# A change to a kernel

A Trainium2 kernel in raw Bass. Each change is traced through the code before it is run; then its result is given, and at the end why.

## The kernel

This version passes the check below. Parts that the changes do not touch are left out, as marked.

~~~python
from contextlib import ExitStack
import concourse.bass as bass
from concourse import mybir
from concourse.alu_op_type import AluOpType as ALU
F32 = mybir.dt.float32
F32R = mybir.dt.float32r
BF16 = mybir.dt.bfloat16
U32 = mybir.dt.uint32
ACT = mybir.ActivationFunctionType
AX_X = mybir.AxisListType.X
P = 128
T = 256
C = 128
H = 16
D = C // H
HEAD_ROWS = 4 * D
HEADS_IN_TILE = 3
SHIFT = HEADS_IN_TILE * HEAD_ROWS
ROWS = SHIFT + 2
HALF = H // 2
TILES = 3
GROUP = 4
GROUPS = H // GROUP
VW = 2 * D
EPS = 1e-5
NEG = -1.0e37
DMA = 16
LEAD = 5
def join_stats(nc, dve, stats, joined, mean, var_eps, joined_1, joined_2, eps_done, n):
# ... lines 30 to 37 left out
    nc.vector.tensor_tensor(var_eps[:, :], joined[:, :, 3], joined[:, :, 4], ALU.add).then_inc(eps_done, 1)
def known(eng, count):
    if not isinstance(count, int):
        eng.lower_val(count)
    return count
def attention(nc, x, ctx_t, g_x, w, x1, scratch):
    B = x.shape[0]
    TC = ctx_t.shape[2]
    CK = ctx_t.shape[1]
    NCH = -(-TC // P)
    TAIL = TC - (NCH - 1) * P
    STEPS = NCH + 2
    BSTEPS = STEPS * GROUPS
    NFULL = TC // 512
    REST = TC - NFULL * 512
    REST_W = REST + REST % 2
    SCALE = float(D) ** -0.5
    assert BSTEPS % 2 == 0 and BSTEPS % 3 == 0 and GROUP * REST_W <= 512
    UNITS = [("cross", qt, i, kc) for qt in range(2) for i in range(GROUP) for kc in range(NFULL)]
    UNITS += [("cross_rest", qt, 0, 0) for qt in range(2)]
    UNITS += [("self_first", 0, 0, 0), ("self_second", 1, 0, 0), ("self_second", 1, 2, 0)]
    NU = len(UNITS)
    def units_at(pos):
        return range(NU * pos // STEPS, NU * (pos + 1) // STEPS)
    def target(j):
        s, pos = divmod(j + LEAD, STEPS)
        ahead, g = divmod(1 + s, GROUPS)
        return ahead, g, pos
    def in_half(g, i):
        h8 = GROUP * (g % 2) + i
        return g // 2, h8, h8 // HEADS_IN_TILE, h8 % HEADS_IN_TILE
    qs, kself_s, kx_s, ys = scratch["q"], scratch["kself"], scratch["kx"], scratch["y"]
    Wq, Wk, Wv, Wcq, Wp = w["Wq"], w["Wk"], w["Wv"], w["Wcq"], w["Wp"]
    with ExitStack() as ctx:
        def sb(name, shape, dt=F32):
            return ctx.enter_context(nc.sbuf_tensor(name, shape, dt))
        def psum(name, shape):
            return ctx.enter_context(nc.psum_tensor(name, shape, F32))
        def sem(name):
            return ctx.enter_context(nc.semaphore(name))
# ... lines 78 to 83 left out
        ident_b = sb("ident_b", [P, P], BF16)
        mask_q = sb("mask_q", [P, 2, T], BF16)
        mask_k = sb("mask_k", [P, 2, T], BF16)
        minus_half = sb("minus_half", [P, 2])
        kx = [sb(f"kx{i}", [ROWS, TILES, TC], F32R) for i in range(2)]
        kself = [sb(f"kself{i}", [ROWS, TILES, T], F32R) for i in range(2)]
        qx = [sb(f"qx{i}", [ROWS, HALF, T], F32R) for i in range(2)]
        qself = [sb(f"qself{i}", [ROWS, HALF, T], F32R) for i in range(2)]
        v_all = sb("v_all", [P, STEPS, C])
        v_half = [sb(f"v_half{i}", [P, STEPS, HALF, VW]) for i in range(2)]
# ... lines 94 to 101 left out
        max_s = sb("max_s", [P, GROUP, 2])
# ... lines 103 to 105 left out
        probs = sb("probs", [P, 3, GROUP * T])
# ... lines 107 to 109 left out
        y_sum = sb("y_sum", [P, T])
        att = sb("att", [P, 2, C])
        x_new = sb("x_new", [P, 2, C])
        ps_s = psum("ps_s", [P, 2, GROUP * T])
        ps_a = psum("ps_a", [P, 2, 512])
        ps_m = psum("ps_m", [P, 512])
        ps_y = psum("ps_y", [P, 2, T])
        consts_in = sem("consts_in")
        zeroed = sem("zeroed")
        ones_set = sem("ones_set")
        masks_zero = sem("masks_zero")
# ... lines 121 to 149 left out
        unit_reduced = sem("unit_reduced")
# ... lines 151 to 156 left out
        scores_ready = sem("scores_ready")
        exp_done = sem("exp_done")
# ... lines 159 to 170 left out
        HALF_DMAS = 3 + 2 + 2 * HEADS_IN_TILE
        NCK = -(-TC // 512)
        NCV = -(-NCH // 4)
        N_CONST = 12
        J_LN, J_XN, J_XT, J_QK, J_CQ, J_REC, J_OUT = 2, 3, 4, 6, 8, 4, 12
        J_CK = [14, 16, 18, 20][:NCK]
        J_CV = [22, 24, 27, 29][:NCV]
        J_V = 31
        J_SHIFT = [STEPS * g + 10 for g in range(GROUPS)]
        block = ctx.enter_context(nc.Block())
        @block.sync
        def _(sp):
            def load_x(c):
                sp.wait_ge(zeroed, 1)
                if not (isinstance(c, int) and c == 0):
                    sp.wait_ge(xn_done, c)
                sp.dma_start(x_in[:, :, :], x[c, :, :].rearrange("(t p) c -> p t c", p=P)).then_inc(x_loaded, DMA)
                sp.wait_ge(zeroed, 1)
                if not (isinstance(c, int) and c == 0):
                    sp.wait_ge(cv_ps, c * NCV)
                sp.dma_start(ctx_in[:, :], ctx_t[c, :, :]).then_inc(ctx_loaded, DMA)
            def store_q_parts(c):
                sp.wait_ge(zeroed, 1)
                sp.wait_ge(qk_lo, c + 1)
                for a in range(2):
                    for b in range(2):
                        sp.dma_start(qs[c, 0, :, a, b, :, :], parts[:, 0, a, :].bitcast(F32)).then_inc(qk_stored, DMA)
                        sp.dma_start(kself_s[c, :, a, b, :, :], parts[:, 1, b, :].bitcast(F32)).then_inc(qk_stored, DMA)
                sp.wait_ge(zeroed, 1)
                sp.wait_ge(cq_lo, c + 1)
                for a in range(2):
                    for b in range(2):
                        sp.dma_start(qs[c, 1, :, a, b, :, :], parts[:, 2, a, :].bitcast(F32)).then_inc(qk_stored, DMA)
            def store_k_parts(c):
                sp.wait_ge(zeroed, 1)
                sp.wait_ge(ck_lo, (c + 1) * NCK)
                for a in range(2):
                    for b in range(2):
                        sp.dma_start(kx_s[c, :, a, b, :, :], ck_parts[:, b, :].bitcast(F32)).then_inc(kx_stored, DMA)
            def load_half(c, half):
                q_rows, k_rows = known(sp, (c + 1) * 12 * DMA), known(sp, (c + 1) * 4 * DMA)
                read = known(sp, (c - 1) * BSTEPS + (half + 1) * (BSTEPS // 2))
                sp.wait_ge(zeroed, 1)
                sp.wait_ge(qk_stored, q_rows)
                sp.wait_ge(kx_stored, k_rows)
                if not (isinstance(c, int) and c == 0):
                    sp.wait_ge(scores_ready, read)
                h0 = half * HALF
                kxr = kx_s[c, h0:h0 + HALF].rearrange("h a b d n -> (h a b d) n")
                ksr = kself_s[c, h0:h0 + HALF].rearrange("h a b d n -> (h a b d) n")
                for g in range(TILES):
                    r0, r1 = g * SHIFT, min((g + 1) * SHIFT, HALF * HEAD_ROWS)
                    sp.dma_start(kx[half][0:r1 - r0, g, :].bitcast(F32), kxr[r0:r1, :]).then_inc(half_in[half], DMA)
                sp.dma_start(kself[half][0:SHIFT, 0:2, :].bitcast(F32),
                             ksr[0:2 * SHIFT, :].rearrange("(g r) n -> r g n", g=2)).then_inc(half_in[half], DMA)
                sp.dma_start(kself[half][0:HALF * HEAD_ROWS - 2 * SHIFT, 2, :].bitcast(F32),
                             ksr[2 * SHIFT:, :]).then_inc(half_in[half], DMA)
                for st, dst in enumerate((qself[half], qx[half])):
                    src = qs[c, st, h0:h0 + HALF].rearrange("h a b d n -> (a b d) h n")
                    for q in range(HEADS_IN_TILE):
                        sp.dma_start(dst[q * HEAD_ROWS:(q + 1) * HEAD_ROWS, q:HALF:HEADS_IN_TILE, :].bitcast(F32),
                                     src[:, q:HALF:HEADS_IN_TILE, :]).then_inc(half_in[half], DMA)
            def store_shift(s, g):
                sp.wait_ge(shift_t_done, s + 1)
# ... lines 235 to 240 left out
                                     shift_t[r:r + n, :].bitcast(F32)).then_inc(shift_in, DMA)
            def store_y(b, g):
                copied = known(sp, GROUPS * b + g + 1)
                sp.wait_ge(zeroed, 1)
                sp.wait_ge(y_copied, copied)
                for i in range(GROUP):
                    sp.dma_start(ys[b, :, GROUP * g + i, :, :].rearrange("s r q -> r s q"),
                                 y_raw[32 * i:32 * i + VW, g % 2, :, :]).then_inc(y_stored[g % 2], DMA)
            def load_y(b):
                stored = known(sp, (b + 1) * (GROUPS // 2) * GROUP * DMA)
                sp.wait_ge(zeroed, 1)
                for even_odd in y_stored:
                    sp.wait_ge(even_odd, stored)
                for st in range(2):
# ... lines 255 to 257 left out
                                     ).then_inc(y_loaded, DMA)
                sp.dma_start(x_res[:, :, :], x[b, :, :].rearrange("(t p) c -> p t c", p=P)).then_inc(xres_loaded, DMA)
            def store_x1(b):
                sp.wait_ge(zeroed, 1)
                sp.wait_ge(x1_done, b + 1)
                sp.dma_start(x1[b, :, :].rearrange("(t p) c -> p t c", p=P), x_new[:, :, :]).then_inc(x1_stored, DMA)
            def element(b, first, last):
                if not last:
                    load_x(b + 1)
                if not first:
                    load_half(b, 1)
                    store_y(b - 1, GROUPS - 1)
                    load_y(b - 1)
                if not last:
                    store_q_parts(b + 1)
                store_shift(GROUPS * b + 1, 1)
                if not first:
                    store_x1(b - 1)
                store_y(b, 0)
                if not last:
                    store_k_parts(b + 1)
                store_shift(GROUPS * b + 2, 2)
                store_y(b, 1)
                if not last:
                    load_half(b + 1, 0)
                store_shift(GROUPS * b + 3, 3)
                store_y(b, 2)
                if not last:
                    store_shift(GROUPS * b + 4, 0)
            for dst, src in ((wq_sb, Wq), (wk_sb, Wk), (wcq_sb, Wcq), (wv_sb, Wv), (wp_sb, Wp),
                             (wck_sb, w["Wck"]), (wcv_sb, w["Wcv"])):
                sp.dma_start(dst[:, :], src).then_inc(consts_in, DMA)
            sp.dma_start(bias_sb[:, :], w["qk_bias"]).then_inc(consts_in, DMA)
            for st, n in enumerate(("bcv", "bv")):
                sp.dma_start(v_bias[:, st, :], w[n].rearrange("(a n) -> a n", a=1).broadcast_to([P, C])).then_inc(consts_in, DMA)
            sp.dma_start(bp_row[:, :], w["bp"].rearrange("(a n) -> a n", a=1).broadcast_to([P, C])).then_inc(consts_in, DMA)
            sp.dma_start(gate_in[:, :], g_x.rearrange("(a n) -> a n", a=1).broadcast_to([P, 1])).then_inc(consts_in, DMA)
            load_x(0)
            store_q_parts(0)
            store_k_parts(0)
            sp.wait_ge(zeroed, 1)
            sp.wait_ge(ones_set, 1)
            load_half(0, 0)
            load_half(0, 1)
# ... lines 302 to 309 left out
            sp.wait_ge(x1_stored, B * DMA)
        @block.tensor
        def _(pe):
            def scores(b, j):
                g, t = divmod(j, STEPS)
                if not (isinstance(b, int) and BSTEPS * b + j < 2):
                    pe.wait_ge(exp_done, BSTEPS * b + j - 1)
                if t == 0:
                    pe.wait_ge(shift_in, (GROUPS * b + g + 1) * 4 * DMA)
                out = ps_s[:, j % 2, :]
                if t < NCH:
                    n = P if t < NCH - 1 else TAIL
                    for i in range(GROUP):
                        half, h8, tile, _ = in_half(g, i)
                        mm = pe.matmul(out[0:n, i * T:(i + 1) * T], kx[half][:, tile, t * P:t * P + n],
                                       qx[half][:, h8, :], start=True, stop=True)
                elif t == NCH:
                    for pair in range(2):
                        pe.matmul(out[:, pair * 512:(pair + 1) * 512], ident_b[:, :],
                                  mask_k[:, 0:1, :].broadcast_to([P, 2, T]), start=True, stop=False)
                        for i in (2 * pair, 2 * pair + 1):
                            half, h8, tile, _ = in_half(g, i)
                            mm = pe.matmul(out[:, i * T:(i + 1) * T], kself[half][:, tile, 0:P],
                                           qself[half][:, h8, :], start=False, stop=(i % 2 == 1))
                else:
                    pe.matmul(out[:, 0:GROUP * P], ident_b[:, :],
                              mask_k[:, 1:2, P:T].broadcast_to([P, GROUP, P]), start=True, stop=False)
                    for i in range(GROUP):
                        half, h8, tile, _ = in_half(g, i)
                        mm = pe.matmul(out[:, i * P:(i + 1) * P], kself[half][:, tile, P:T],
                                       qself[half][:, h8, P:T], start=False, stop=(i == GROUP - 1))
                mm.then_inc(scores_ready, 1)
            def unit(b, g, u):
                number = NU * (GROUPS * b + g) + u
                if not (isinstance(b, int) and number < 2):
                    pe.wait_ge(unit_reduced, number - 1)
                kind, qt, i0, kc = UNITS[u]
                out = ps_a[:, (g + u) % 2, :]
                q = slice(qt * P, (qt + 1) * P)
                if kind == "cross":
                    half, h8, tile, _ = in_half(g, i0)
                    mm = pe.matmul(out, qx[half][0:SHIFT, h8, q], kx[half][0:SHIFT, tile, kc * 512:(kc + 1) * 512],
                                   start=True, stop=True)
                elif kind == "cross_rest":
                    for i in range(GROUP):
                        half, h8, tile, _ = in_half(g, i)
                        mm = pe.matmul(out[:, i * REST_W:(i + 1) * REST_W], qx[half][0:SHIFT, h8, q],
                                       kx[half][0:SHIFT, tile, TC - REST_W:TC], start=True, stop=True)
                elif kind == "self_first":
                    pe.matmul(out, ident_b[:, :], mask_q[:, 0:1, 0:P].broadcast_to([P, GROUP, P]), start=True, stop=False)
                    for i in range(GROUP):
                        half, h8, tile, _ = in_half(g, i)
                        mm = pe.matmul(out[:, i * P:(i + 1) * P], qself[half][0:SHIFT, h8, q],
                                       kself[half][0:SHIFT, tile, 0:P], start=False, stop=(i == GROUP - 1))
                else:
                    pe.matmul(out, ident_b[:, :], mask_q[:, 1:2, :].broadcast_to([P, 2, T]), start=True, stop=False)
                    for i in (i0, i0 + 1):
                        half, h8, tile, _ = in_half(g, i)
                        mm = pe.matmul(out[:, (i - i0) * T:(i - i0 + 1) * T], qself[half][0:SHIFT, h8, q],
                                       kself[half][0:SHIFT, tile, :], start=False, stop=(i == i0 + 1))
                mm.then_inc(unit_ready, 1)
            def operands_here(b, g):
                if g % 2 == 0:
                    pe.wait_ge(half_in[g // 2], (b + 1) * HALF_DMAS * DMA)
            def pv(b, j):
                g, t = divmod(j, STEPS)
                pe.wait_ge(exp_done, BSTEPS * b + j + 1)
                if t == 0:
                    if not (isinstance(b, int) and GROUPS * b + g == 0):
                        pe.wait_ge(y_copied, GROUPS * b + g)
                    if g % 2 == 0:
                        pe.wait_ge(vhalf_done[g // 2], b + 1)
                for i in range(GROUP):
                    half, h8, _, _ = in_half(g, i)
                    if t < NCH:
                        n = P if t < NCH - 1 else TAIL
                        mm = pe.matmul(ps_y[32 * i:32 * i + VW, 0, :], v_half[half][0:n, t, h8, :],
                                       probs[0:n, j % 3, i * T:(i + 1) * T], start=(t == 0), stop=(t == NCH - 1))
                    elif t == NCH:
                        mm = pe.matmul(ps_y[32 * i:32 * i + VW, 1, :], v_half[half][:, t, h8, :],
                                       probs[:, j % 3, i * T:(i + 1) * T], start=True, stop=False)
                    else:
                        mm = pe.matmul(ps_y[32 * i:32 * i + VW, 1, P:T], v_half[half][:, t, h8, :],
                                       probs[:, j % 3, i * P:(i + 1) * P], start=False, stop=True)
                mm.then_inc(pv_done, 1)
            def shift_job(s):
                pe.wait_ge(shift_lo, s + 1)
                pe.transpose(ps_m[0:4 * GROUP * 2, 0:P], shift[:, :, :].rearrange("p a n -> p (a n)").bitcast(F32),
                             ident[:, :]).then_inc(shift_ps, 1)
            def xn_job(c):
                pe.wait_ge(xn_done, c + 1)
                if not (isinstance(c, int) and c == 0):
                    pe.wait_ge(shift_t_done, GROUPS * c - GROUPS + 1)
                for t in range(2):
                    mm = pe.transpose(ps_m[:, t * P:(t + 1) * P], xn[:, t, :], ident[:, :])
                mm.then_inc(xnt_ps, 1)
# ... lines 406 to 441 left out
                mm.then_inc(out_ps, 1)
            def element(b, first, last):
                for j in range(BSTEPS):
                    if j + 1 < BSTEPS:
                        scores(b, j + 1)
                    elif not last:
                        scores(b + 1, 0)
                    ahead, g, pos = target(j)
                    mine = [] if last and ahead else list(units_at(pos))
                    if mine and pos == 0:
                        operands_here(b + ahead, g)
                    for u in mine[:1]:
                        unit(b + ahead, g, u)
                    if not last:
                        if j == J_XT:
                            xn_job(b + 1)
# ... lines 458 to 488 left out
                        if k == 2 and last or k == 3:
                            pe.wait_ge(shift_t_done, GROUPS * b + k + 1)
                        shift_job(GROUPS * b + 1 + k)
                    for u in mine[1:]:
                        unit(b + ahead, g, u)
                    pv(b, j)
            pe.wait_ge(consts_in, N_CONST * DMA)
            pe.wait_ge(masks_set, 4)
            pe.wait_ge(zeroed, 1)
            pe.wait_ge(ones_set, 1)
            xn_job(0)
            qk_job(0)
            cq_job(0)
            for n in range(NCK):
                ck_job(0, n)
            for n in range(NCV):
                cv_job(0, n)
            v_job(0)
            operands_here(0, 0)
            for u in range(NU):
                unit(0, 0, u)
            pe.wait_ge(v_done, 1)
            shift_job(0)
            for pos in range(LEAD):
                for u in units_at(pos):
                    unit(0, 1, u)
            scores(0, 0)
            element(0, True, False)
            with pe.Fori(1, B - 1) as b:
                element(b, False, False)
# ... lines 519 to 522 left out
        def _(act):
            def exp(b, j):
                g, t = divmod(j, STEPS)
                act.wait_ge(scores_ready, BSTEPS * b + j + 1)
                if not (isinstance(b, int) and BSTEPS * b + j < 3):
                    act.wait_ge(pv_done, BSTEPS * b + j - 2)
                n = TAIL if t == NCH - 1 else P
                width = GROUP * P if t == NCH + 1 else GROUP * T
                act.activation(probs[0:n, j % 3, 0:width], ps_s[0:n, j % 2, 0:width], ACT.Exp,
                               scale=SCALE).then_inc(exp_done, 1)
            def copy_y(b, g):
                act.wait_ge(pv_done, BSTEPS * b + (g + 1) * STEPS)
                if not (isinstance(b, int) and GROUPS * b + g < 2):
                    act.wait_ge(y_stored[g % 2], (GROUPS // 2 * b + g // 2) * GROUP * DMA)
                act.activation(y_raw[:, g % 2, :, :], ps_y[:, :, :], ACT.Copy).then_inc(y_copied, 1)
# ... lines 538 to 542 left out
            def qk(c):
                act.wait_ge(qk_ps, c + 1)
                if not (isinstance(c, int) and c == 0):
                    act.wait_ge(qk_stored, c * 12 * DMA)
                for i in range(2):
                    a = act.activation(parts[:, i, 0, :], ps_m[:, i * T:(i + 1) * T], ACT.Identity, bias=bias_sb[:, i:i + 1])
                a.then_inc(qk_hi, 1)
            def cq(c):
                act.wait_ge(cq_ps, c + 1)
                act.activation(parts[:, 2, 0, :], ps_m[:, 0:T], ACT.Identity, bias=bias_sb[:, 2:3]).then_inc(cq_hi, 1)
# ... lines 553 to 575 left out
            def element(b, first, last):
                for j in range(BSTEPS):
                    if j + 1 < BSTEPS:
                        exp(b, j + 1)
                    elif not last:
                        exp(b + 1, 0)
                    if j % STEPS == STEPS - 1:
                        copy_y(b, j // STEPS)
                    if not last:
                        if j == J_XT:
                            xnt(b + 1)
                        if j == J_QK:
                            qk(b + 1)
                        if j == J_CQ:
                            cq(b + 1)
                        if j in J_CK:
                            ck(b + 1, J_CK.index(j))
                        if j in J_CV:
                            cv(b + 1, J_CV.index(j))
                    if j in J_SHIFT and not (last and j == J_SHIFT[-1]):
                        shift_rows(GROUPS * b + 1 + J_SHIFT.index(j))
            act.wait_ge(consts_in, N_CONST * DMA)
            act.activation(gate[:, :], gate_in[:, :], ACT.Tanh).then_inc(gate_set, 1)
            act.wait_ge(zeroed, 1)
            xnt(0)
            qk(0)
            cq(0)
            for n in range(NCK):
                ck(0, n)
            for n in range(NCV):
                cv(0, n)
            shift_rows(0)
            exp(0, 0)
# ... lines 609 to 613 left out
        def _(dve):
            def reduce_unit(b, g, u):
                dve.wait_ge(unit_ready, NU * (GROUPS * b + g) + u + 1)
                kind, qt, i0, kc = UNITS[u]
                src = ps_a[:, (g + u) % 2, :]
                if kind == "cross":
                    out = max_x[:, i0, qt, kc:kc + 1]
                elif kind == "cross_rest":
                    out, src = max_x[:, :, qt, NFULL], src[:, 0:GROUP * REST_W].rearrange("p (i n) -> p i n", n=REST_W)
                elif kind == "self_first":
                    out, src = max_s[:, :, 0], src.rearrange("p (i n) -> p i n", n=P)
                else:
                    out, src = max_s[:, i0:i0 + 2, 1], src.rearrange("p (i n) -> p i n", n=T)
                nc.vector.tensor_reduce(out, src, AX_X, ALU.max).then_inc(unit_reduced, 1)
            def shift_parts(b, g):
                s = GROUPS * b + g
                dve.wait_ge(unit_reduced, NU * (s + 1))
                if not (isinstance(s, int) and s == 0):
                    dve.wait_ge(shift_ps, s)
# ... lines 633 to 640 left out
                nc.vector.tensor_tensor(shift[:, 1, :], flat, shift[:, 0, :].bitcast(F32), ALU.subtract).then_inc(shift_lo, 1)
            def ln_stats(c):
                dve.wait_ge(x_loaded, (c + 1) * DMA)
                for t in range(2):
                    a = nc.vector.bn_stats(stats[:, t, :], x_in[:, t, :])
                a.then_inc(stats_done, 1)
                dve.wait_ge(stats_done, c + 1)
                join_stats(nc, dve, stats, joined, mean, var_eps, joined_1, joined_2, eps_done, c)
            def ln_apply(c):
                dve.wait_ge(rstd_done, c + 1)
                for t in range(2):
                    a = nc.vector.tensor_scalar(xn[:, t, :], x_in[:, t, :], mean[:, t:t + 1], rstd[:, t:t + 1],
                                                ALU.subtract, ALU.mult)
                a.then_inc(xn_done, 1)
            def lo_part(out_lo, hi, src, bias):
                return nc.vector.scalar_tensor_tensor(out_lo, src, bias, hi.bitcast(F32), ALU.add, ALU.subtract)
            def qk(c):
                dve.wait_ge(qk_hi, c + 1)
                for i in range(2):
                    a = lo_part(parts[:, i, 1, :], parts[:, i, 0, :], ps_m[:, i * T:(i + 1) * T], bias_sb[:, i:i + 1])
                a.then_inc(qk_lo, 1)
            def cq(c):
                dve.wait_ge(cq_hi, c + 1)
                lo_part(parts[:, 2, 1, :], parts[:, 2, 0, :], ps_m[:, 0:T], bias_sb[:, 2:3]).then_inc(cq_lo, 1)
# ... lines 665 to 714 left out
                            reciprocals(b - 1)
                        if j == J_OUT + 1:
                            residual(b - 1)
            nc.vector.memset(ps_y[:, :, :], 0.0)
            nc.vector.memset(v_all[:, :, :], 0.0)
            for i in range(2):
                nc.vector.memset(v_half[i][:, :, :, :], 1.0)
                nc.vector.memset(kx[i][:, :, :].bitcast(F32), 0.0)
                nc.vector.memset(kself[i][:, :, :].bitcast(F32), 0.0)
                nc.vector.memset(qx[i][:, :, :].bitcast(F32), 0.0)
                a = nc.vector.memset(qself[i][:, :, :].bitcast(F32), 0.0)
            a.then_inc(zeroed, 1)
            dve.wait_ge(zeroed, 1)
            for i in range(2):
                nc.vector.memset(kx[i][SHIFT:ROWS, :, :].bitcast(F32), 1.0)
                a = nc.vector.memset(kself[i][SHIFT:ROWS, :, :].bitcast(F32), 1.0)
            a.then_inc(ones_set, 1)
            ln_stats(0)
            ln_apply(0)
            dve.wait_ge(consts_in, N_CONST * DMA)
            qk(0)
            cq(0)
# ... lines 737 to 753 left out
        def _(pool):
            def fill_v_half(b, half):
                pool.wait_ge(cv_done, (b + 1) * NCV)
                pool.wait_ge(v_done, b + 1)
                if not (isinstance(b, int) and b == 0):
                    pool.wait_ge(pv_done, (b - 1) * BSTEPS + (half + 1) * (BSTEPS // 2))
                for st, (n0, n1) in enumerate(((0, NCH), (NCH, NCH + 2))):
                    src = v_all[:, n0:n1, half * HALF * D:(half + 1) * HALF * D].rearrange("p n (h d) -> p n h d", d=D)
                    bias = v_bias[:, st:st + 1, half * HALF * D:(half + 1) * HALF * D].rearrange("p n (h d) -> p n h d", d=D)
                    a = nc.gpsimd.tensor_tensor(v_half[half][:, n0:n1, :, 0:D], src,
                                                bias.broadcast_to([P, n1 - n0, HALF, D]), ALU.add)
                a.then_inc(vhalf_done[half], 1)
            def rstd_of(c):
                pool.wait_ge(eps_done, c + 1)
                nc.gpsimd.tensor_tensor(rstd[:, :], var_eps[:, :], minus_half[:, :], ALU.pow).then_inc(rstd_done, 1)
            def normalise(b):
                pool.wait_ge(rec_done, b + 1)
                nc.gpsimd.tensor_tensor(y_nrm[:, :, :], y_in[:, :, 0, :], y_rec[:, :, :], ALU.mult).then_inc(nrm_done, 1)
                pool.wait_ge(nrm_done, b + 1)
                if not (isinstance(b, int) and b == 0):
                    pool.wait_ge(out_ps, b)
                nc.gpsimd.tensor_tensor(y_sum[:, :], y_nrm[:, 0, :], y_nrm[:, 1, :], ALU.add).then_inc(ysum_done, 1)
            def element(b, first, last):
                if not first:
                    fill_v_half(b, 1)
                if not last:
                    rstd_of(b + 1)
                if not first:
                    normalise(b - 1)
                if not last:
                    fill_v_half(b + 1, 0)
            nc.gpsimd.memset(minus_half[:, :], -0.5).then_inc(masks_zero, 1)
            for m in (ident, ident_b):
                nc.gpsimd.memset(m[:, :], 0.0).then_inc(masks_zero, 1)
            for m in (mask_q, mask_k):
                nc.gpsimd.memset(m[:, :, :], 0.0).then_inc(masks_zero, 1)
            pool.wait_ge(masks_zero, 5)
            for m in (ident, ident_b):
                nc.gpsimd.affine_select(out=m[:, :], in_=m[:, :], compare_op=ALU.not_equal, fill=1.0, base=0,
                                        pattern=[[-1, P]], channel_multiplier=1).then_inc(masks_set, 1)
            nc.gpsimd.affine_select(out=mask_q[:, :, :], in_=mask_q[:, :, :], compare_op=ALU.is_ge, fill=NEG, base=0,
                                    pattern=[[P, 2], [-1, T]], channel_multiplier=1).then_inc(masks_set, 1)
            nc.gpsimd.affine_select(out=mask_k[:, :, :], in_=mask_k[:, :, :], compare_op=ALU.is_ge, fill=NEG, base=0,
                                    pattern=[[-P, 2], [1, T]], channel_multiplier=-1).then_inc(masks_set, 1)
            rstd_of(0)
            pool.wait_ge(zeroed, 1)
            pool.wait_ge(consts_in, N_CONST * DMA)
            fill_v_half(0, 0)
            fill_v_half(0, 1)
            element(0, True, False)
            with pool.Fori(1, B - 1) as b:
                element(b, False, False)
            element(B - 1, False, True)
            normalise(B - 1)
def experts(nc, x1, g_f, w, out):
    R = x1.shape[0]
    E, _, HID = w["w1"].shape
    TR = 512
    NT = R // TR
    SUB = TR // P
    M = HID // P
    NE = E + 1
    with ExitStack() as ctx:
        def sb(name, shape, dt=F32):
            return ctx.enter_context(nc.sbuf_tensor(name, shape, dt))
        def psum(name, shape):
            return ctx.enter_context(nc.psum_tensor(name, shape, F32))
        def sem(name):
            return ctx.enter_context(nc.semaphore(name))
# ... lines 823 to 874 left out
        N_W = 8
        block = ctx.enter_context(nc.Block())
        @block.sync
        def _(sp):
# ... lines 879 to 892 left out
            sp.dma_start(rw2_sb[:, :, :], w["rw2"].rearrange("(m p) e -> p m e", p=P)).then_inc(w_in, DMA)
            sp.dma_start(rb2_row[:, :], w["rb2"].rearrange("(a n) -> a n", a=1).broadcast_to([P, E])).then_inc(w_in, DMA)
            sp.dma_start(b2_sb[:, :], w["b2"]).then_inc(w_in, DMA)
            sp.dma_start(gate_in[:, :], g_f.rearrange("(a n) -> a n", a=1).broadcast_to([P, 1])).then_inc(w_in, DMA)
            with sp.Fori(0, NT // 2 - 1) as i:
                for slot in range(2):
# ... lines 899 to 921 left out
            def hidden_slot(slot, e):
                return (slot * NE + e) % 2
# ... lines 924 to 978 left out
        def _(act):
# ... lines 980 to 1001 left out
            def tile(r, slot, last):
                for e in range(NE):
                    silu(r, slot, e)
                    if e == 2:
                        act.wait_ge(diff_done, r + 1)
                        act.activation(half_tanh[:, :], diff[:, :], ACT.Tanh, scale=0.5).then_inc(tanh_done, 1)
                    if e == 3:
                        act.wait_ge(gates_ps, r + 1)
# ... lines 1010 to 1118 left out
        def _(pool):
            def rstd_of(r):
                pool.wait_ge(eps_done, r + 1)
                nc.gpsimd.tensor_tensor(rstd[:, :], var_eps[:, :], minus_half[:, :], ALU.pow).then_inc(rstd_done, 1)
            nc.gpsimd.memset(minus_half[:, :], -0.5)
            nc.gpsimd.memset(ident[:, :], 0.0).then_inc(ident_set, 1)
            pool.wait_ge(ident_set, 1)
            nc.gpsimd.affine_select(out=ident[:, :], in_=ident[:, :], compare_op=ALU.not_equal, fill=1.0, base=0,
                                    pattern=[[-1, P]], channel_multiplier=1).then_inc(ident_set, 1)
            with pool.Fori(0, NT) as r:
                rstd_of(r)
def build(nc, a, out):
    B, _, _ = a["x"].shape
    TC = a["ctx_t"].shape[2]
    scratch = {
        "q": nc.dram_tensor("q_rows", [B, 2, H, 2, 2, D, T], F32, kind="Internal").ap(),
        "kself": nc.dram_tensor("kself_rows", [B, H, 2, 2, D, T], F32, kind="Internal").ap(),
        "kx": nc.dram_tensor("kx_rows", [B, H, 2, 2, D, TC], F32, kind="Internal").ap(),
        "y": nc.dram_tensor("y_rows", [B, 2, H, VW, T], F32, kind="Internal").ap(),
    }
    x1 = nc.dram_tensor("x1", [B, T, C], F32, kind="Internal").ap()
# ... lines 1140 to 1143 left out
def kernel(**inputs):
# ... lines 1145 to 1157 left out
    for n, v in i.items():
        v = np.ascontiguousarray(v)
        arrays[f"in_{n}"] = v
        aps[n] = nc.dram_tensor(f"in_{n}", v.shape, _mybir.dt.from_np(v.dtype), kind="ExternalInput").ap()
    out = nc.dram_tensor("out", i["x"].shape, _mybir.dt.from_np(i["x"].dtype), kind="ExternalOutput").ap()
# ... lines 1163 to 1166 left out
~~~

## The check

Each version is built for the chip and then run in the instruction-level simulator with its race detector on. The run must end, and the outputs must be finite and agree with the reference within bounds. A version can fail by a data race, a semaphore race, a deadlock, NaN or inf, wrong values, a read of memory that it has not written, or a refusal by the build. The simulator fills memory that was never written with NaN and refuses most reads of bytes that still belong to an earlier tile.

## Change 1, to the kernel above

~~~diff
--- before.py
+++ after.py
@@ -52,11 +52,13 @@
     REST = TC - NFULL * 512
     REST_W = REST + REST % 2
     SCALE = float(D) ** -0.5
-    assert BSTEPS % 2 == 0 and BSTEPS % 3 == 0 and GROUP * REST_W <= 512
+    BANKS = 3
+    assert BSTEPS % BANKS == 0 and GROUP * REST_W <= 512
     UNITS = [("cross", qt, i, kc) for qt in range(2) for i in range(GROUP) for kc in range(NFULL)]
     UNITS += [("cross_rest", qt, 0, 0) for qt in range(2)]
-    UNITS += [("self_first", 0, 0, 0), ("self_second", 1, 0, 0), ("self_second", 1, 2, 0)]
+    UNITS += [("self", qt, i, 0) for qt in range(2) for i in (0, 2)]
     NU = len(UNITS)
+    assert NU % BANKS == 0
     def units_at(pos):
         return range(NU * pos // STEPS, NU * (pos + 1) // STEPS)
     def target(j):
@@ -110,8 +112,8 @@
         y_sum = sb("y_sum", [P, T])
         att = sb("att", [P, 2, C])
         x_new = sb("x_new", [P, 2, C])
-        ps_s = psum("ps_s", [P, 2, GROUP * T])
-        ps_a = psum("ps_a", [P, 2, 512])
+        ps_s = psum("ps_s", [P, BANKS, 2, T])
+        ps_a = psum("ps_a", [P, BANKS, 512])
         ps_m = psum("ps_m", [P, 512])
         ps_y = psum("ps_y", [P, 2, T])
         consts_in = sem("consts_in")
@@ -172,7 +174,7 @@
         NCK = -(-TC // 512)
         NCV = -(-NCH // 4)
         N_CONST = 12
-        J_LN, J_XN, J_XT, J_QK, J_CQ, J_REC, J_OUT = 2, 3, 4, 6, 8, 4, 12
+        J_LN, J_XN, J_XT, J_QK, J_CQ, J_REC, J_OUT = 2, 3, 4, 6, 8, 8, 12
         J_CK = [14, 16, 18, 20][:NCK]
         J_CV = [22, 24, 27, 29][:NCV]
         J_V = 31
@@ -209,7 +211,7 @@
                         sp.dma_start(kx_s[c, :, a, b, :, :], ck_parts[:, b, :].bitcast(F32)).then_inc(kx_stored, DMA)
             def load_half(c, half):
                 q_rows, k_rows = known(sp, (c + 1) * 12 * DMA), known(sp, (c + 1) * 4 * DMA)
-                read = known(sp, (c - 1) * BSTEPS + (half + 1) * (BSTEPS // 2))
+                read = known(sp, 2 * (c - 1) * BSTEPS + (half + 1) * BSTEPS)
                 sp.wait_ge(zeroed, 1)
                 sp.wait_ge(qk_stored, q_rows)
                 sp.wait_ge(kx_stored, k_rows)
@@ -310,41 +312,35 @@
             sp.wait_ge(x1_stored, B * DMA)
         @block.tensor
         def _(pe):
-            def scores(b, j):
+            def scores(b, j, pair):
                 g, t = divmod(j, STEPS)
-                if not (isinstance(b, int) and BSTEPS * b + j < 2):
-                    pe.wait_ge(exp_done, BSTEPS * b + j - 1)
-                if t == 0:
+                k = 2 * (BSTEPS * b + j) + pair
+                if not (isinstance(k, int) and k < BANKS):
+                    pe.wait_ge(exp_done, k - BANKS + 1)
+                if t == 0 and pair == 0:
                     pe.wait_ge(shift_in, (GROUPS * b + g + 1) * 4 * DMA)
-                out = ps_s[:, j % 2, :]
-                if t < NCH:
-                    n = P if t < NCH - 1 else TAIL
-                    for i in range(GROUP):
-                        half, h8, tile, _ = in_half(g, i)
-                        mm = pe.matmul(out[0:n, i * T:(i + 1) * T], kx[half][:, tile, t * P:t * P + n],
+                out = ps_s[:, (2 * j + pair) % BANKS, :, :]
+                own = t - NCH
+                if own >= 0:
+                    qs_ = slice(own * P, (own + 1) * P)
+                    pe.matmul(out[:, :, qs_], ident_b[:, :], mask_k[:, own:own + 1, qs_].broadcast_to([P, 2, P]),
+                              start=True, stop=False, skip_group_check=True)
+                for i in (2 * pair, 2 * pair + 1):
+                    half, h8, tile, _ = in_half(g, i)
+                    if own < 0:
+                        n = P if t < NCH - 1 else TAIL
+                        mm = pe.matmul(out[0:n, i % 2, :], kx[half][:, tile, t * P:t * P + n],
                                        qx[half][:, h8, :], start=True, stop=True)
-                elif t == NCH:
-                    for pair in range(2):
-                        pe.matmul(out[:, pair * 512:(pair + 1) * 512], ident_b[:, :],
-                                  mask_k[:, 0:1, :].broadcast_to([P, 2, T]), start=True, stop=False)
-                        for i in (2 * pair, 2 * pair + 1):
-                            half, h8, tile, _ = in_half(g, i)
-                            mm = pe.matmul(out[:, i * T:(i + 1) * T], kself[half][:, tile, 0:P],
-                                           qself[half][:, h8, :], start=False, stop=(i % 2 == 1))
-                else:
-                    pe.matmul(out[:, 0:GROUP * P], ident_b[:, :],
-                              mask_k[:, 1:2, P:T].broadcast_to([P, GROUP, P]), start=True, stop=False)
-                    for i in range(GROUP):
-                        half, h8, tile, _ = in_half(g, i)
-                        mm = pe.matmul(out[:, i * P:(i + 1) * P], kself[half][:, tile, P:T],
-                                       qself[half][:, h8, P:T], start=False, stop=(i == GROUP - 1))
+                    else:
+                        mm = pe.matmul(out[:, i % 2, :], kself[half][:, tile, own * P:(own + 1) * P],
+                                       qself[half][:, h8, :], start=False, stop=(i % 2 == 1), skip_group_check=True)
                 mm.then_inc(scores_ready, 1)
             def unit(b, g, u):
                 number = NU * (GROUPS * b + g) + u
-                if not (isinstance(b, int) and number < 2):
-                    pe.wait_ge(unit_reduced, number - 1)
+                if not (isinstance(number, int) and number < BANKS):
+                    pe.wait_ge(unit_reduced, number - BANKS + 1)
                 kind, qt, i0, kc = UNITS[u]
-                out = ps_a[:, (g + u) % 2, :]
+                out = ps_a[:, u % BANKS, :]
                 q = slice(qt * P, (qt + 1) * P)
                 if kind == "cross":
                     half, h8, tile, _ = in_half(g, i0)
@@ -355,25 +351,22 @@
                         half, h8, tile, _ = in_half(g, i)
                         mm = pe.matmul(out[:, i * REST_W:(i + 1) * REST_W], qx[half][0:SHIFT, h8, q],
                                        kx[half][0:SHIFT, tile, TC - REST_W:TC], start=True, stop=True)
-                elif kind == "self_first":
-                    pe.matmul(out, ident_b[:, :], mask_q[:, 0:1, 0:P].broadcast_to([P, GROUP, P]), start=True, stop=False)
-                    for i in range(GROUP):
-                        half, h8, tile, _ = in_half(g, i)
-                        mm = pe.matmul(out[:, i * P:(i + 1) * P], qself[half][0:SHIFT, h8, q],
-                                       kself[half][0:SHIFT, tile, 0:P], start=False, stop=(i == GROUP - 1))
                 else:
-                    pe.matmul(out, ident_b[:, :], mask_q[:, 1:2, :].broadcast_to([P, 2, T]), start=True, stop=False)
+                    out = out.rearrange("p (i n) -> p i n", n=T)
+                    pe.matmul(out[:, :, q], ident_b[:, :], mask_q[:, qt:qt + 1, q].broadcast_to([P, 2, P]),
+                              start=True, stop=False, skip_group_check=True)
                     for i in (i0, i0 + 1):
                         half, h8, tile, _ = in_half(g, i)
-                        mm = pe.matmul(out[:, (i - i0) * T:(i - i0 + 1) * T], qself[half][0:SHIFT, h8, q],
-                                       kself[half][0:SHIFT, tile, :], start=False, stop=(i == i0 + 1))
+                        mm = pe.matmul(out[:, i - i0, :], qself[half][0:SHIFT, h8, q],
+                                       kself[half][0:SHIFT, tile, :], start=False, stop=(i == i0 + 1),
+                                       skip_group_check=True)
                 mm.then_inc(unit_ready, 1)
             def operands_here(b, g):
                 if g % 2 == 0:
                     pe.wait_ge(half_in[g // 2], (b + 1) * HALF_DMAS * DMA)
             def pv(b, j):
                 g, t = divmod(j, STEPS)
-                pe.wait_ge(exp_done, BSTEPS * b + j + 1)
+                pe.wait_ge(exp_done, 2 * (BSTEPS * b + j) + 2)
                 if t == 0:
                     if not (isinstance(b, int) and GROUPS * b + g == 0):
                         pe.wait_ge(y_copied, GROUPS * b + g)
@@ -390,7 +383,7 @@
                                        probs[:, j % 3, i * T:(i + 1) * T], start=True, stop=False)
                     else:
                         mm = pe.matmul(ps_y[32 * i:32 * i + VW, 1, P:T], v_half[half][:, t, h8, :],
-                                       probs[:, j % 3, i * P:(i + 1) * P], start=False, stop=True)
+                                       probs[:, j % 3, i * T + P:(i + 1) * T], start=False, stop=True)
                 mm.then_inc(pv_done, 1)
             def shift_job(s):
                 pe.wait_ge(shift_lo, s + 1)
@@ -442,16 +435,17 @@
                 mm.then_inc(out_ps, 1)
             def element(b, first, last):
                 for j in range(BSTEPS):
-                    if j + 1 < BSTEPS:
-                        scores(b, j + 1)
-                    elif not last:
-                        scores(b + 1, 0)
                     ahead, g, pos = target(j)
                     mine = [] if last and ahead else list(units_at(pos))
-                    if mine and pos == 0:
-                        operands_here(b + ahead, g)
-                    for u in mine[:1]:
-                        unit(b + ahead, g, u)
+                    for pair in range(2):
+                        if j + 1 < BSTEPS:
+                            scores(b, j + 1, pair)
+                        elif not last:
+                            scores(b + 1, 0, pair)
+                        if mine and pos == 0 and pair == 0:
+                            operands_here(b + ahead, g)
+                        if mine:
+                            unit(b + ahead, g, mine[pair])
                     if not last:
                         if j == J_XT:
                             xn_job(b + 1)
@@ -489,8 +483,6 @@
                         if k == 2 and last or k == 3:
                             pe.wait_ge(shift_t_done, GROUPS * b + k + 1)
                         shift_job(GROUPS * b + 1 + k)
-                    for u in mine[1:]:
-                        unit(b + ahead, g, u)
                     pv(b, j)
             pe.wait_ge(consts_in, N_CONST * DMA)
             pe.wait_ge(masks_set, 4)
@@ -512,7 +504,8 @@
             for pos in range(LEAD):
                 for u in units_at(pos):
                     unit(0, 1, u)
-            scores(0, 0)
+            scores(0, 0, 0)
+            scores(0, 0, 1)
             element(0, True, False)
             with pe.Fori(1, B - 1) as b:
                 element(b, False, False)
@@ -523,13 +516,15 @@
         def _(act):
             def exp(b, j):
                 g, t = divmod(j, STEPS)
-                act.wait_ge(scores_ready, BSTEPS * b + j + 1)
                 if not (isinstance(b, int) and BSTEPS * b + j < 3):
                     act.wait_ge(pv_done, BSTEPS * b + j - 2)
                 n = TAIL if t == NCH - 1 else P
-                width = GROUP * P if t == NCH + 1 else GROUP * T
-                act.activation(probs[0:n, j % 3, 0:width], ps_s[0:n, j % 2, 0:width], ACT.Exp,
-                               scale=SCALE).then_inc(exp_done, 1)
+                q0 = P if t == NCH + 1 else 0
+                dst = probs[0:n, j % 3, :].rearrange("p (i q) -> p i q", q=T)
+                for pair in range(2):
+                    act.wait_ge(scores_ready, 2 * (BSTEPS * b + j) + pair + 1)
+                    act.activation(dst[:, 2 * pair:2 * pair + 2, q0:T], ps_s[0:n, (2 * j + pair) % BANKS, :, q0:T],
+                                   ACT.Exp, scale=SCALE).then_inc(exp_done, 1)
             def copy_y(b, g):
                 act.wait_ge(pv_done, BSTEPS * b + (g + 1) * STEPS)
                 if not (isinstance(b, int) and GROUPS * b + g < 2):
@@ -615,15 +610,13 @@
             def reduce_unit(b, g, u):
                 dve.wait_ge(unit_ready, NU * (GROUPS * b + g) + u + 1)
                 kind, qt, i0, kc = UNITS[u]
-                src = ps_a[:, (g + u) % 2, :]
+                src = ps_a[:, u % BANKS, :]
                 if kind == "cross":
                     out = max_x[:, i0, qt, kc:kc + 1]
                 elif kind == "cross_rest":
                     out, src = max_x[:, :, qt, NFULL], src[:, 0:GROUP * REST_W].rearrange("p (i n) -> p i n", n=REST_W)
-                elif kind == "self_first":
-                    out, src = max_s[:, :, 0], src.rearrange("p (i n) -> p i n", n=P)
                 else:
-                    out, src = max_s[:, i0:i0 + 2, 1], src.rearrange("p (i n) -> p i n", n=T)
+                    out, src = max_s[:, i0:i0 + 2, qt], src.rearrange("p (i n) -> p i n", n=T)[:, :, 0:(qt + 1) * P]
                 nc.vector.tensor_reduce(out, src, AX_X, ALU.max).then_inc(unit_reduced, 1)
             def shift_parts(b, g):
                 s = GROUPS * b + g
@@ -715,12 +708,13 @@
                             reciprocals(b - 1)
                         if j == J_OUT + 1:
                             residual(b - 1)
+            ln_stats(0)
+            ln_apply(0)
             nc.vector.memset(ps_y[:, :, :], 0.0)
-            nc.vector.memset(v_all[:, :, :], 0.0)
+            nc.vector.memset(v_all[64:P, NCH - 1, :], 0.0)
             for i in range(2):
-                nc.vector.memset(v_half[i][:, :, :, :], 1.0)
-                nc.vector.memset(kx[i][:, :, :].bitcast(F32), 0.0)
-                nc.vector.memset(kself[i][:, :, :].bitcast(F32), 0.0)
+                nc.vector.memset(kx[i][64:ROWS, TILES - 1, :].bitcast(F32), 0.0)
+                nc.vector.memset(kself[i][64:ROWS, TILES - 1, :].bitcast(F32), 0.0)
                 nc.vector.memset(qx[i][:, :, :].bitcast(F32), 0.0)
                 a = nc.vector.memset(qself[i][:, :, :].bitcast(F32), 0.0)
             a.then_inc(zeroed, 1)
@@ -729,8 +723,6 @@
                 nc.vector.memset(kx[i][SHIFT:ROWS, :, :].bitcast(F32), 1.0)
                 a = nc.vector.memset(kself[i][SHIFT:ROWS, :, :].bitcast(F32), 1.0)
             a.then_inc(ones_set, 1)
-            ln_stats(0)
-            ln_apply(0)
             dve.wait_ge(consts_in, N_CONST * DMA)
             qk(0)
             cq(0)
@@ -783,6 +775,8 @@
                 if not last:
                     fill_v_half(b + 1, 0)
             nc.gpsimd.memset(minus_half[:, :], -0.5).then_inc(masks_zero, 1)
+            pool.wait_ge(masks_zero, 1)
+            rstd_of(0)
             for m in (ident, ident_b):
                 nc.gpsimd.memset(m[:, :], 0.0).then_inc(masks_zero, 1)
             for m in (mask_q, mask_k):
@@ -795,7 +789,8 @@
                                     pattern=[[P, 2], [-1, T]], channel_multiplier=1).then_inc(masks_set, 1)
             nc.gpsimd.affine_select(out=mask_k[:, :, :], in_=mask_k[:, :, :], compare_op=ALU.is_ge, fill=NEG, base=0,
                                     pattern=[[-P, 2], [1, T]], channel_multiplier=-1).then_inc(masks_set, 1)
-            rstd_of(0)
+            for i in range(2):
+                nc.gpsimd.memset(v_half[i][:, :, :, D:VW], 1.0)
             pool.wait_ge(zeroed, 1)
             pool.wait_ge(consts_in, N_CONST * DMA)
             fill_v_half(0, 0)
~~~

### Trace

1. The diff, hunk by hunk.
 - Constants: `BANKS = 3`, a new assert on BSTEPS, four "self" units in place of three, `assert NU % BANKS == 0`.
 - PSUM: `ps_s` becomes [P, 3, 2, T] and `ps_a` becomes [P, 3, 512].
 - `J_REC` goes from 4 to 8.
 - `load_half`: the `read` threshold on `scores_ready` is doubled.
 - PE `scores` works by pair, with `ps_s` slot `(2*j+pair) % BANKS`. `unit` uses `ps_a` slot `u % BANKS`, and the masks cover only the diagonal columns.
 - `pv`: the `exp_done` threshold and the `probs` columns of the last step change.
 - PE `element` interleaves two pairs with `mine[pair]`, and the prologue issues two `scores` calls.
 - ACT `exp` makes two activations per step.
 - DVE `reduce_unit` uses the new slots and `max_s[..., qt]`.
 - DVE prologue: `ln_stats(0)` and `ln_apply(0)` move ahead of the memsets. The memsets of `v_all`, `kx` and `kself` shrink, and that of `v_half` goes.
 - Pool prologue: `rstd_of(0)` moves up behind a wait on `masks_zero`, and `v_half[..., D:VW]` is set to 1.0.

2. PSUM space. `ps_s` takes 3*2*256*4 = 6144 B, three banks. `ps_a` takes 3*512*4 = 6144 B, three banks. `ps_m` and `ps_y` take 2048 B each. The total is 16384 B, exactly the eight banks that the Trainium skill's page "PSUM — Partial Sum Buffer" gives per partition. Each slot is one whole bank.

3. Unit count. NU = 8*NFULL + 2 + 4. With four `J_CK` entries and NFULL = 3, NU = 30. REST is at most 128 by the assert, so a nonzero REST gives NCH = 13, STEPS = 15 and two units per position. TC itself is not printed; under that shape `mine[pair]` has exactly indices 0 and 1, and 30 % 3 = 0. BSTEPS = 60 is divisible by 3.

4. Does the score ring stay ordered? Pair k = 2*(60b+j)+pair waits for `exp_done >= k-2`. For k = 0, 1, 2 there is no wait. For k = 3 (j = 1, pair 1, slot 0) it waits for 1, the exp of k = 0, which read slot 0. For k = 60 it waits for 58, so pair 57 is done, slot 0 again. At k = 120 (b = 1) the slot is 0 because 120 % 3 = 0, and the wait is 118, which covers pair 117. Each slot's reader is covered by the count.

5. `unit` uses the same arithmetic: number 3 waits for `unit_reduced >= 1`, and 30 % 3 = 0 keeps `u % 3` in step with `number % 3` across groups. `reduce_unit` reads the same slot after `unit_ready` reaches number+1.

6. Are the masks and bits right? At own = 0, the mask matmul with start=True clears the bank's bits and writes columns 0..127 of both heads. The kself matmuls with start=False then add on those columns and overwrite columns 128..255, whose bits are clear. Keys 0..127 against queries 128..255 need no mask. At own = 1 only columns 128..255 are masked; the first 128 hold unmasked values, but `q0 = P` skips them in `exp`, and `pv` reads `i*T+P` to `(i+1)*T`. For "self" with qt = 0 the reduce takes columns 0..127 only; with qt = 1 it takes all 256. All agree.

7. `load_half`: element c-1 contributes 2*60 scores increments, and half 0 needs 2*60*(c-1)+60, half 1 needs +120. That matches the formula. `pv` waits for 2*(60b+j)+2, both exps.

8. The shrunken memsets. `kx` tile 2 receives 256-192 = 64 rows by DMA, and rows 64..97 are zeroed. Tiles 0 and 1 receive rows 0..95, and rows 96, 97 get 1.0. `kself` is the same. The starts 64 and 96 are quadrant starts. `v_all[64:P, NCH-1]` is enough only if TAIL is at least 64; TAIL rests on a TC in lines left out. The D:VW columns of `v_half` come from Pool, and 0:D from `fill_v_half`.

9. The prologue on DVE. It now begins with `ln_stats(0)`, whose first line is `dve.wait_ge(x_loaded, (c + 1) * DMA)`, so `x_loaded >= 16`. The instruction `a.then_inc(zeroed, 1)` stands after `ln_apply(0)` and the memsets in the same DVE stream. Who raises `x_loaded` to 16?

10. The printed producer is SP's `load_x(0)`: `sp.dma_start(x_in[:, :, :], ...).then_inc(x_loaded, DMA)`. The first line of `load_x` is `sp.wait_ge(zeroed, 1)`, with no condition on c, and the diff leaves it alone. SP issues the twelve constant DMAs, enters `load_x(0)` and stops with `zeroed` = 0.

11. Could anything else raise `zeroed`? The printed code has one increment, on the last `qself` memset of DVE. DVE reaches it only after x has been loaded. Could another DMA feed `x_loaded`? The threshold (c+1)*16 allows one load per element, and `load_x` supplies exactly that one; a second source would break the count. Before the change the memsets preceded `ln_stats(0)`, so `zeroed` rose first and SP went on.

12. The state at the stop: DVE waits for `x_loaded >= 16` at 0, and SP waits for `zeroed >= 1` at 0. Pool passes `masks_zero >= 1` and then stops in `rstd_of(0)` on `eps_done >= 1`, which comes from `join_stats` on DVE behind the same wait. PE passes `consts_in` and stops on `masks_set >= 4`, since Pool has not made the masks. ACT does its Tanh and stops on `zeroed`. No engine can move.

13. Remaining places. `J_REC = 8` keeps reciprocals before `J_OUT = 12`, and `load_y` stands before `store_q_parts` on SP, so that order does not close a cycle. The new Pool wait on `masks_zero >= 1` can be met only by the first memset, since the others are issued after it. Three-dimensional outputs on one bank stay within a single bank.

14. Weighing. The ring, mask and threshold changes hold on the printed lines. The TAIL question is open but is reached only after `zeroed` is raised. The cycle between DVE and SP is met on every schedule, before any output is made: the move of `ln_stats(0)` ahead of the `zeroed` increment is expected to stop the kernel, so the forecast is a deadlock.

Verdict before the run: it deadlocks (chance of passing: 3 in 100).

### Result

The version deadlocked.

~~~text
DeadlockException: Deadlock detected!
simulate(): machine quiescent with 22 timeline(s) still parked — deadlock:
  core 0 I-4724: parked on SemWait { wait: SyncWait { sync_type: semaphore, id: 101, ant_name: Some("zeroed"), wait_mode: sem_ge_imm, wait_value: Some(1), wait_reg: None }, receive_overhead_ns: 4 }
  core 0 I-6325: parked on SemWait { wait: SyncWait { sync_type: semaphore, id: 106, ant_name: Some("x_loaded"), wait_mode: sem_ge_imm, wait_value: Some(16), wait_reg: None }, receive_overhead_ns: 7 }
  core 0 I-65: parked on SemWait { wait: SyncWait { sync_type: semaphore, id: 101, ant_name: Some("zeroed"), wait_mode: sem_ge_imm, wait_value: Some(1), wait_reg: None }, receive_overhead_ns: 0 }
[cut]
~~~

## Trying a fix

Step 12 found it, on steps 9 to 11: I-6325, parked on `x_loaded` for 16, matches DVE's `ln_stats(0)`; I-4724 and I-65 await `zeroed` 1 (the message is cut). The x load in `load_x` must not await `zeroed`, since no printed memset touches `x_in`; the early statistics stay.

~~~diff
--- before.py
+++ after.py
@@ -184,5 +184,4 @@
         def _(sp):
             def load_x(c):
-                sp.wait_ge(zeroed, 1)
                 if not (isinstance(c, int) and c == 0):
                     sp.wait_ge(xn_done, c)
~~~

SP now loads x after the constants, so DVE can finish `ln_stats(0)`, Pool can run `rstd_of(0)`, and DVE goes on to raise `zeroed`. The context load keeps its own wait, and later x loads still wait for `xn_done`. The rings and PSUM total hold on the printed lines. The main risk is hidden until now: `v_all` is cleared only from row 64 of its last chunk, so a TAIL below 64 would leave NaN, and the left-out DVE loop is unseen. Chance of passing: 85 in 100.

The patched version passed the check.

The patched version passes: with the x load free of `zeroed`, the prologue completes and the rest agrees within the check's bounds at the tested shape. It was not run on a chip. The patch cures the fault and gives up no part of the change. The context load still waits for `zeroed`, though no printed memset writes `ctx_in`. No hunk was tested alone, and TAIL is still not printed.

## Why change 1 failed

The deciding rule comes from the code: a wait holds everything behind it in its engine's stream, increments included. Before the change, DVE did its memsets and raised `zeroed` ahead of `ln_stats(0)`, so SP's wait was harmless. The Trainium skill's page "Debugging Trainium Hangs" names an unsatisfiable set of semaphore waits as a usual cause of a hang, so a chip would hang too; that is not run.

The trace in hindsight. Steps 9 to 11 decided it and hold: they placed the `x_loaded` wait ahead of the only printed increment of `zeroed`, and that wait's DMA behind `sp.wait_ge(zeroed, 1)`. Recounted: PSUM 6144 + 6144 + 2048 + 2048 = 16384 B; 24 + 2 + 4 = 30 units; 7 + 1 + 2 + 1 + 1 = 12 constant DMAs. Step 3 inferred a shape from a TC that is not printed, and step 8 left TAIL open. The failing run settles neither. The patched version keeps the rings, the masks and the short `v_all` memset, so under the check these hold for the tested shape.

To carry over. When work that waits for a DMA is moved ahead of a semaphore increment on the same engine, check whether the queue that issues that DMA first waits for that very semaphore, directly or through the waits of other engines.
